# Earlier Wo preparation, re-ordered start of the attention pipeline, and a split final down-projection tile with its output stores

A Trainium2 kernel in raw Bass, reviewed for correctness before it was run.

## The reference

~~~python
import numpy as np
import jax
import jax.numpy as jnp
def _softmax(x, axis=-1):
    return jax.nn.softmax(x, axis=axis)
def _gelu(x):
    return jax.nn.gelu(x, approximate=True)
def _silu(x):
    return jax.nn.silu(x)
def _sigmoid(x):
    return jax.nn.sigmoid(x)
def _layernorm(x, axis=-1, eps=1e-05):
    m = jnp.mean(x, axis=axis, keepdims=True)
    v = jnp.var(x, axis=axis, keepdims=True)
    return (x - m) / jnp.sqrt(v + eps)
def _scatter_add(tgt, idx, src, axis=0):
    return tgt.at[idx].add(src)
def _segment_sum(src, seg, n):
    return jax.ops.segment_sum(src, seg, n)
kernel_name = 'mk_xattn_ffn_d1_seqx_r8_068f8f'
def setup_inputs(seed: int=0):
    np.random.seed(seed)
    _w = jnp.asarray
    def _rec_inputs():
        import jax
        import jax.numpy as jnp
        _rk = jax.random.key(seed)
        x = -0.0005207 + 1.001 * jax.random.normal(jax.random.fold_in(_rk, 1), (8, 128, 512), jnp.float32)
        _lenS = 128 - jax.random.randint(jax.random.fold_in(_rk, 7), (8,), 0, max(1, 128 // 4) + 1, jnp.int32)
        _lenS2 = 128 - jax.random.randint(jax.random.fold_in(_rk, 8), (8,), 0, max(1, 128 // 4) + 1, jnp.int32)
        _ctx_4096P = jax.random.normal(jax.random.fold_in(_rk, 11), (8, 16, 512), jnp.float32)
        _ctx_4096c = jax.random.dirichlet(jax.random.fold_in(_rk, 511), 0.3 * jnp.ones((16,), jnp.float32), (8, 128))
        _ctx_4096t = jnp.einsum('bsk,bkd->bsd', _ctx_4096c, _ctx_4096P)
        _ctx_4096t = _ctx_4096t * jax.lax.rsqrt(jnp.mean(jnp.square(_ctx_4096t)) + 1e-12) * 0.953939
        ctx_4096 = -0.00010331 + 0.999899 * (_ctx_4096t + 0.3 * jax.random.normal(jax.random.fold_in(_rk, 611), (8, 128, 512), jnp.float32))
        return (x, ctx_4096)
    x, ctx_4096 = _rec_inputs()
    def _L0_xattn_setup():
        import jax, jax.numpy as jnp
        import numpy as np
        import math
        HIDDEN = 512
        N_HEADS = 32
        HEAD_DIM = 128
        N_KV_HEADS = 4
        N_GROUPS = N_HEADS // N_KV_HEADS
        key = jax.random.key(seed)
        ks = jax.random.split(key, 6)
        B, NL, S = (8, 64, 512)
        latents = jax.random.normal(ks[0], (B, NL, HIDDEN), dtype=jnp.float32)
        context = jax.random.normal(ks[1], (B, S, HIDDEN), dtype=jnp.float32)
        scale = 1.0 / math.sqrt(HIDDEN)
        Wq = jax.random.normal(ks[2], (HIDDEN, N_HEADS * HEAD_DIM), dtype=jnp.float32) * scale
        Wk = jax.random.normal(ks[3], (HIDDEN, N_KV_HEADS * HEAD_DIM), dtype=jnp.float32) * scale
        Wv = jax.random.normal(ks[4], (HIDDEN, N_KV_HEADS * HEAD_DIM), dtype=jnp.float32) * scale
        Wo = jax.random.normal(ks[5], (N_HEADS * HEAD_DIM, HIDDEN), dtype=jnp.float32) * scale
        return {'latents': latents, 'context': context, 'Wq': Wq, 'Wk': Wk, 'Wv': Wv, 'Wo': Wo}
    _L0_xattn_all = _L0_xattn_setup()
    _L0_xattn_in = {k: v for k, v in _L0_xattn_all.items() if k in ('Wq', 'Wk', 'Wv', 'Wo')}
    del _L0_xattn_all
    def _L0_ffn_setup():
        import jax, jax.numpy as jnp
        import numpy as np
        BLOCK = 32
        WBITS = 4
        ABITS = 16
        def _ste(x, dq):
            return x + jax.lax.stop_gradient(dq - x)
        def block_qdq_weight(w, block=BLOCK, bits=WBITS):
            out_f, in_f = w.shape
            wb = w.reshape(out_f, in_f // block, block)
            qmax = 2 ** (bits - 1) - 1
            scale = jnp.maximum(jnp.max(jnp.abs(wb), axis=-1, keepdims=True) / qmax, 1e-12)
            wq = jnp.clip(jnp.round(wb / scale), -qmax - 1, qmax) * scale
            return _ste(w, wq.reshape(out_f, in_f))
        def act_qdq(x, bits=ABITS):
            qmax = 2 ** bits - 1
            mn = jnp.minimum(jnp.min(x), 0.0)
            mx = jnp.maximum(jnp.max(x), 0.0)
            scale = jnp.maximum((mx - mn) / qmax, 1e-12)
            zp = jnp.clip(jnp.round(-mn / scale), 0, qmax)
            q = jnp.clip(jnp.round(x / scale) + zp, 0, qmax)
            return _ste(x, (q - zp) * scale)
        def fixed_qdq(x, scale, zp=0.0, bits=ABITS):
            qmax = 2 ** bits - 1
            q = jnp.clip(jnp.round(x / scale) + zp, 0, qmax)
            return _ste(x, (q - zp) * scale)
        key = jax.random.key(seed)
        k1, k2, k3, k4 = jax.random.split(key, 4)
        H, I = (512, 1376)
        x = jax.random.normal(k1, (2, 256, H), dtype=jnp.float32)
        w_gate = jax.random.normal(k2, (I, H), dtype=jnp.float32) * H ** (-0.5)
        w_up = jax.random.normal(k3, (I, H), dtype=jnp.float32) * H ** (-0.5)
        w_down = jax.random.normal(k4, (H, I), dtype=jnp.float32) * I ** (-0.5)
        return {'x': x, 'w_gate': w_gate, 'w_up': w_up, 'w_down': w_down}
    _L0_ffn_all = _L0_ffn_setup()
    _L0_ffn_in = {k: v for k, v in _L0_ffn_all.items() if k in ('w_gate', 'w_up', 'w_down')}
    del _L0_ffn_all
    return {'x': x, 'ctx_4096': ctx_4096, 'L0_xattn_Wq': _L0_xattn_in['Wq'], 'L0_xattn_Wk': _L0_xattn_in['Wk'], 'L0_xattn_Wv': _L0_xattn_in['Wv'], 'L0_xattn_Wo': _L0_xattn_in['Wo'], 'L0_ffn_w_gate': _L0_ffn_in['w_gate'], 'L0_ffn_w_up': _L0_ffn_in['w_up'], 'L0_ffn_w_down': _L0_ffn_in['w_down']}
def reference(x, ctx_4096, L0_xattn_Wq, L0_xattn_Wk, L0_xattn_Wv, L0_xattn_Wo, L0_ffn_w_gate, L0_ffn_w_up, L0_ffn_w_down):
    import jax
    import jax.numpy as jnp
    def _L0_xattn_ref(latents, context, Wq, Wk, Wv, Wo):
        import jax, jax.numpy as jnp
        import numpy as np
        import math
        HIDDEN = 512
        N_HEADS = 32
        HEAD_DIM = 128
        N_KV_HEADS = 4
        N_GROUPS = N_HEADS // N_KV_HEADS
        b, q_len, _ = latents.shape
        kv_len = q_len + context.shape[1]
        hidden_states = jnp.concatenate([context, latents], axis=1)
        q = (latents @ Wq).reshape(b, q_len, N_KV_HEADS, N_GROUPS, HEAD_DIM)
        k = (hidden_states @ Wk).reshape(b, kv_len, N_KV_HEADS, HEAD_DIM)
        v = (hidden_states @ Wv).reshape(b, kv_len, N_KV_HEADS, HEAD_DIM)
        scale = 1.0 / math.sqrt(HEAD_DIM)
        scores = jnp.einsum('bqhgd,bkhd->bhgqk', q, k) * scale
        attn = jax.nn.softmax(scores.astype(jnp.float32), axis=-1).astype(q.dtype)
        out = jnp.einsum('bhgqk,bkhd->bqhgd', attn, v)
        out = out.reshape(b, q_len, N_HEADS * HEAD_DIM)
        return out @ Wo
    def _L0_ffn_ref(x, w_gate, w_up, w_down):
        import jax, jax.numpy as jnp
        import numpy as np
        BLOCK = 32
        WBITS = 4
        ABITS = 16
        def _ste(x, dq):
            return x + jax.lax.stop_gradient(dq - x)
        def block_qdq_weight(w, block=BLOCK, bits=WBITS):
            out_f, in_f = w.shape
            wb = w.reshape(out_f, in_f // block, block)
            qmax = 2 ** (bits - 1) - 1
            scale = jnp.maximum(jnp.max(jnp.abs(wb), axis=-1, keepdims=True) / qmax, 1e-12)
            wq = jnp.clip(jnp.round(wb / scale), -qmax - 1, qmax) * scale
            return _ste(w, wq.reshape(out_f, in_f))
        def act_qdq(x, bits=ABITS):
            qmax = 2 ** bits - 1
            mn = jnp.minimum(jnp.min(x), 0.0)
            mx = jnp.maximum(jnp.max(x), 0.0)
            scale = jnp.maximum((mx - mn) / qmax, 1e-12)
            zp = jnp.clip(jnp.round(-mn / scale), 0, qmax)
            q = jnp.clip(jnp.round(x / scale) + zp, 0, qmax)
            return _ste(x, (q - zp) * scale)
        def fixed_qdq(x, scale, zp=0.0, bits=ABITS):
            qmax = 2 ** bits - 1
            q = jnp.clip(jnp.round(x / scale) + zp, 0, qmax)
            return _ste(x, (q - zp) * scale)
        sigmoid_scale = 1.0 / 65536.0
        wg = block_qdq_weight(w_gate)
        wu = block_qdq_weight(w_up)
        wd = block_qdq_weight(w_down)
        xq = act_qdq(x)
        up = act_qdq(jnp.einsum('bsh,ih->bsi', xq, wu))
        gate = act_qdq(jnp.einsum('bsh,ih->bsi', xq, wg))
        sig = fixed_qdq(jax.nn.sigmoid(gate), sigmoid_scale)
        gate = act_qdq(gate * sig)
        o = act_qdq(gate * up)
        return jnp.einsum('bsi,hi->bsh', o, wd)
    x = x + _L0_xattn_ref(_layernorm(x, axis=-1), ctx_4096, L0_xattn_Wq, L0_xattn_Wk, L0_xattn_Wv, L0_xattn_Wo)
    x = x + _L0_ffn_ref(_layernorm(x, axis=-1), L0_ffn_w_gate, L0_ffn_w_up, L0_ffn_w_down)
    return x
_drawn_inputs = setup_inputs
def setup_inputs(seed=0):
    import zlib
    import numpy as np
    out = dict(_drawn_inputs(seed))
    spreads = {}
    factors = {}
    for name, (base, spread) in spreads.items():
        noise = np.random.default_rng([zlib.crc32(name.encode()), seed]).standard_normal(out[name].shape)
        drawn = base * np.exp(spread * noise) if base else spread * noise
        out[name] = jnp.asarray(drawn.astype(out[name].dtype))
    for name, factor in factors.items():
        out[name] = (out[name] * factor).astype(out[name].dtype)
    return out
~~~

## The kernel before

This version passed the check below.

Parts that the change does not touch are left out, as marked.

~~~python
from contextlib import ExitStack
import concourse.bass as bass
from concourse import mybir
F32 = mybir.dt.float32
F16 = mybir.dt.float16
I32 = mybir.dt.int32
ALU = mybir.AluOpType
ACT = mybir.ActivationFunctionType
AX = mybir.AxisListType
P = 128
B, T, H = 8, 128, 512
TOK = B * T
HC = H // P
NG, GH, D = 4, 8, 128
FF = 1376
FT = -(-FF // P)
BLK = 32
QUADS = 16
UNITS = 3 * FT
X_SCALE = 2.0 ** 6
W_SCALE = 2.0 ** 10
QKV_SCALE = 2.0 ** 6
P_SCALE = 2.0 ** 12
PROJ_OUT = QKV_SCALE / (X_SCALE * W_SCALE)
HEAD_OUT = QKV_SCALE / (P_SCALE * QKV_SCALE)
WO_OUT = 1.0 / (QKV_SCALE * W_SCALE)
SCORE = float(D) ** -0.5 / QKV_SCALE ** 2
QMAX = 65535.0
ROUND1 = 1.5 * 2.0 ** 23
SIG_STEPS = 65536.0
WMAX = 7.0
KB = 256
AHEAD = 2
Q_AHEAD = 6
STEPS = NG * QUADS
LATE = STEPS - Q_AHEAD
CAP = QMAX + 0.5 - 2.0 ** -6
SIG_TOP = 11.090339630053647
P_FIRST = 8
OQ_PIECES = [(0, 0, 2), (0, 2, 5), (0, 5, FT)] + [(b, *span) for b in range(1, B) for span in ((0, 5), (5, FT))]
X2_AT = {60: (0, 1), 61: (2, 3), 62: (4, 5), 63: (6,)}
EARLY = 4
SLOT_OF = (5, 9, 13, 25)
WO_AT = (1, 2, 3, 4, 5, 6, 13, 14)
WQ_AT = (7, 8, 8, 9, 10, 10, 11, 11)
# ... lines 46 to 56 left out
def build(nc, x, ctx_t, wq, wk, wv, wo, w_units, w_ready, out):
    stack = ExitStack()
    with stack:
        arena = stack.enter_context(nc.sbuf_tensor("arena", [P, 204 * KB], F32))
# ... lines 61 to 64 left out
        def small(name, shape, dt=F32):
            return stack.enter_context(nc.sbuf_tensor(name, shape, dt))
        def sem(name):
            return stack.enter_context(nc.semaphore(name))
# ... lines 69 to 122 left out
        QX, QG, QU, QP, QO = range(5)
        psum = stack.enter_context(nc.psum_tensor("bank", [P, 8, 512], F32))
        banks = [psum[:, i, :] for i in range(8)]
        SC, OB, YB, QB, WB = 0, 4, 5, 6, 7
# ... lines 127 to 175 left out
        def _(sp):
            for c in range(HC):
                sp.dma_start(wkv_raw[:, 0, c], wk_d[:, c]).then_inc(wk_loaded[c], 16)
                sp.dma_start(ctx_raw[:, c, 0:512], ctx_d[:, c, 0:512]).then_inc(ctx_loaded[c], 16)
            sp.dma_start(ctx_raw[:, :, 512:TOK], ctx_d[:, :, 512:TOK]).then_inc(ctx_loaded[HC], 16)
            sp.dma_start(wkv_raw[:, 1], wv_d).then_inc(wv_loaded, 16)
            sp.dma_start(y, x_d).then_inc(x_loaded, 16)
            def load_wq(n):
                if n >= 2:
                    sp.wait_ge(wq_lo, n - 1)
                sp.dma_start(wq_raw[:, n % 2], wq_d[:, :, n * D:(n + 1) * D]).then_inc(wq_loaded[n % 2], 16)
            def load_wo(n):
                if n >= 2:
                    sp.wait_ge(wo_lo, n - 1)
                sp.dma_start(wo_raw[:, n % 2], wo[n * D:(n + 1) * D, :]).then_inc(wo_loaded[n % 2], 16)
            def load_unit(v):
                if v >= 1:
                    sp.wait_ge(w_norm, v)
                sp.dma_start(f_raw, units_d[:, v, :]).then_inc(f_loaded, 16)
            def store_unit(v):
                sp.wait_ge(w_lo, v + 1)
                sp.dma_start(ready_d[:, v, :], f_out[:, v % 2].rearrange("p r n -> p (r n)")).then_inc(w_stored[v % 2], 16)
            def turn_p(t):
                sp.wait_ge(p_lo, t + 1)
                sp.dma_start_transpose(pt_s[:, t % 2].rearrange("p r c (h t) -> p (r c h) t", h=4),
                                       p_16[:, t % 2].rearrange("p r n -> p (r n)")).then_inc(pt_loaded[t % 2], 16)
            def load_turned(dst, u, loaded):
                sp.dma_start_transpose(dst.rearrange("p r (c n) -> p (r c) n", n=P), w_ready[u]).then_inc(loaded, 16)
            for n in range(2):
                load_wq(n)
                load_wo(n)
            load_unit(0)
            for slot in range(32):
                if 17 < slot <= 23:
                    load_wq(slot - 16)
                if 25 < slot <= 31:
                    load_wo(slot - 24)
                for v in units_in(slot, 4):
                    store_unit(v)
                for v in units_in(slot, 1):
                    load_unit(v + 1)
            turn_p(0)
            for t in range(STEPS):
                for v in units_at(t, 4):
                    store_unit(v)
                for n in wo_at(t - 1):
                    load_wo(n + 2) if (n + 2) % GH >= 2 else None
                for n in wq_at(t - 1):
                    load_wq(n + 2) if (n + 2) % GH >= 2 else None
                if t % QUADS == 5 and t < STEPS - QUADS:
                    load_wq((t // QUADS + 1) * GH)
                    load_wq((t // QUADS + 1) * GH + 1)
# ... lines 228 to 235 left out
                if t == STEPS - QUADS + 1:
                    sp.wait_ge(pv_mm, STEPS - QUADS)
                    for j, s in enumerate(w_stored):
                        sp.wait_ge(s, 16 * ((2 * FT + 1 - j) // 2))
                if STEPS - QUADS + 1 <= t < STEPS - QUADS + 1 + FT:
                    u = t - (STEPS - QUADS + 1)
                    load_turned(wgu[:, u], u, wg_loaded)
                    load_turned(wgu[:, FT + u], FT + u, wu_loaded)
            for j, s in enumerate(w_stored):
                sp.wait_ge(s, 16 * ((UNITS + 1 - j) // 2))
            sp.wait_ge(wo_mm, STEPS)
            for u in range(FT):
                load_turned(wd_s[:, u], 2 * FT + u, wd_loaded)
            for b in range(B):
                sp.wait_ge(y_ready, b + 1)
                sp.dma_start(out_d[:, b, :], y[:, b, :]).then_inc(stored, 16)
            sp.wait_ge(stored, 16 * B)
        @block.tensor
        def _(pe):
            def three(bank, a, b, chunks, start=True, stop=True):
                last = None
                for c in range(chunks):
                    for n, (i, j) in enumerate(((0, 0), (0, 1), (1, 0))):
                        last = nc.tensor.matmul(bank, a(i, c), b(j, c), start=start and c == 0 and n == 0,
                                                stop=stop and c == chunks - 1 and n == 2)
                return last
            def k_tile(slot, n, half, g):
                pe.wait_ge(kv_free, n)
                three(banks[g][:, :], lambda r, c: wkv_s[:, 0, r, c, g * D:(g + 1) * D],
                      lambda r, c: src_t[:, slot, r, c, half * 512:(half + 1) * 512], HC).then_inc(kv_mm, 1)
            def v_tile(slot, n, tile, j):
                pe.wait_ge(kv_free, n)
                three(banks[j][:, :], lambda r, c: src_t[:, slot, r, c, tile * P:(tile + 1) * P],
                      lambda r, c: wkv_s[:, 1, r, c, :], HC).then_inc(kv_mm, 1)
            def transpose_x(b):
                pe.wait_ge(ln_out, b + 1)
                pe.wait_ge(xt_free, b + 1)
                for c in range(HC):
                    mm = nc.tensor.transpose(banks[4 + b % 4][:, c * P:(c + 1) * P], xln[:, b, c * P:(c + 1) * P], ident[:, :])
                mm.then_inc(xt_mm, 1)
            def keep_warm(n):
                for _ in range(n):
                    nc.tensor.matmul(banks[OB][:, :], warm[:, 0:P], warm[:, :], start=True, stop=True)
            pe.wait_ge(warm_set, 1)
            keep_warm(8)
            pe.wait_ge(kv_free, NG)
            for c in range(HC):
                pe.wait_ge(wk_lo, c + 1)
                pe.wait_ge(src_lo, c + 1)
                for g in range(NG):
                    for n, (i, j) in enumerate(((0, 0), (0, 1), (1, 0))):
                        mm = nc.tensor.matmul(banks[g][:, :], wkv_s[:, 0, i, c, g * D:(g + 1) * D], src_t[:, 0, j, c, 0:512],
                                              start=c == 0 and n == 0, stop=c == HC - 1 and n == 2)
                    if c == HC - 1:
                        mm.then_inc(kv_mm, 1)
            pe.wait_ge(src_lo, HC + 1)
            for g in range(NG):
# ... lines 293 to 301 left out
            for i in range(2):
                pe.wait_ge(xt_free, i * 4 + 8)
                for g in range(NG):
                    k_tile(5, i * 4 + 16 + g + 1, i, g)
            def q_head(f, i):
                h, pair = 2 * (f % 4) + i, f % QUADS // 4
                return three(banks[QB + f % 2][:, i * 256:i * 256 + 256],
                             lambda r, c: wq_s[:, r, c, h * D:(h + 1) * D],
                             lambda r, c: src_t[:, 5, r, c, pair * 256:(pair + 1) * 256], HC)
            def q_first(f):
                if f % QUADS < 4:
                    pe.wait_ge(wq_lo, f // QUADS * GH + 2 * (f % QUADS) + 2)
                if f >= 2:
                    pe.wait_ge(q_lo, f - 1)
                q_head(f, 0)
            def q_second(f):
                q_head(f, 1).then_inc(q_mm, 1)
            def scores(t):
                g, k = t // QUADS, t % QUADS
                b, hq, buf = k // 2, k % 2, t // 4 % 2
                if t % 4 < 2:
                    pe.wait_ge(q_lo, t + 2 + t % 4)
                for j in range(2):
                    if t >= 2:
                        pe.wait_ge(exp_out, 4 * t - 6 + 2 * j)
                    for hh in (2 * j, 2 * j + 1):
                        h = hq * 4 + hh
                        o = banks[SC + 2 * (t % 2) + j][:, (hh % 2) * 256:(hh % 2) * 256 + 256].rearrange("p (u t) -> p u t", u=2)
                        for n, (i, r) in enumerate(((0, 0), (0, 1), (1, 0))):
                            mm = nc.tensor.matmul(o, q_s[:, buf, i, h, (b % 2) * P:(b % 2) * P + P],
                                                  kv5[:, g + 1, r, :, b * P:(b + 1) * P], start=n == 0, stop=n == 2)
                mm.then_inc(sc_mm, 1)
            def head_out(t):
                g, b = t // QUADS, t % QUADS // 2
                pe.wait_ge(pt_loaded[t % 2], 16 * (t // 2 + 1))
                for c in range(2):
                    for n, (i, r) in enumerate(((0, 0), (0, 1), (1, 0))):
                        mm = nc.tensor.matmul(banks[OB][:, :], kv[:, g + 1, 2 + i, (c * B + b) * P:(c * B + b + 1) * P],
                                              pt_s[:, t % 2, r, c, :], start=c == 0 and n == 0, stop=c == 1 and n == 2)
                mm.then_inc(pv_mm, 1)
            def project(t):
                par, hq = t // QUADS % 2, t % 2
                if t % QUADS == 0:
                    pe.wait_ge(wo_lo, t // QUADS * GH + GH)
                if hq == 0 and t >= 2:
                    pe.wait_ge(y_add, t // 2)
                pe.wait_ge(o_hi, t + 1)
                for hh in range(4):
                    for r in range(2):
                        nc.tensor.matmul(banks[YB][:, :], o_s[:, 0, hh * P:(hh + 1) * P], wo_s[:, par, r, hq * 4 + hh, :],
                                         start=hq == 0 and hh == 0 and r == 0, stop=False)
                pe.wait_ge(o_lo, t + 1)
                for hh in range(4):
                    mm = nc.tensor.matmul(banks[YB][:, :], o_s[:, 1, hh * P:(hh + 1) * P], wo_s[:, par, 0, hq * 4 + hh, :],
                                          start=False, stop=hq == 1 and hh == 3)
                mm.then_inc(wo_mm, 1)
            def transpose_x2(b):
                pe.wait_ge(ln2_out, b + 1)
                if b >= 2:
                    pe.wait_ge(x2_copied, b - 1)
                for c in range(HC):
                    mm = nc.tensor.transpose(banks[QB + b % 2][:, c * P:(c + 1) * P], xln2[:, b, c * P:(c + 1) * P], ident[:, :])
                mm.then_inc(x2_mm, 1)
            pe.wait_ge(xt_free, 12)
            pe.wait_ge(kv_free, 28)
            for f in range(4):
                q_first(f)
                q_second(f)
                if f == 1:
                    scores(0)
                if f == 3:
                    scores(1)
            for i in range(B):
                if i >= 2:
                    pe.wait_ge(kv_free, 27 + i)
                three(banks[OB + i % 2][:, :], lambda r, c: src_t[:, 5, r, c, i * P:(i + 1) * P],
                      lambda r, c: wkv_s[:, 1, r, c, :], HC).then_inc(kv_mm, 1)
            for f in range(4, Q_AHEAD):
                q_first(f)
                q_second(f)
            pe.wait_ge(kv_free, 36)
            for t in range(STEPS):
                f = t + Q_AHEAD
                if t + AHEAD < STEPS:
                    scores(t + AHEAD)
                for b in X2_AT.get(t, ()):
                    transpose_x2(b)
                if t >= 1:
                    project(t - 1)
                if f < STEPS:
                    q_first(f)
                head_out(t)
                if f < STEPS:
# ... lines 395 to 398 left out
            pe.wait_ge(worst_out, 1)
            nc.tensor.transpose(banks[SC][0:2, 0:P], worst[:, :], ident[:, :]).then_inc(x_turned, 1)
            pe.wait_ge(ones_set, 1)
            pe.wait_ge(x_diag, 1)
            nc.tensor.matmul(banks[SC + 1][:, 0:2], ones[0:2, :], x_worst[0:2, 1:3], start=True, stop=True).then_inc(x_spread, 1)
            keep_warm(12)
            def ffn_part(m, th, t, c, bank):
# ... lines 406 to 409 left out
                return mm
            def gate_tiles(th, first):
                for t in range(first, FT):
                    pe.wait_ge(g_free, th * FT + t + 1)
                    for c in range(HC):
                        mm = ffn_part(0, th, t, c, t % 4)
                    mm.then_inc(g_mm, 1)
            pe.wait_ge(wg_loaded, 16 * FT)
            for c in range(HC):
                pe.wait_ge(xq_lo, c + 1)
                for t in range(3):
                    mm = ffn_part(0, 0, t, c, t)
                    if c == HC - 1:
                        mm.then_inc(g_mm, 1)
            for c in range(HC):
                mm = ffn_part(0, 0, 3, c, 3)
            mm.then_inc(g_mm, 1)
            gate_tiles(0, 4)
            pe.wait_ge(g_free, FT + 1)
            for c in range(HC):
                pe.wait_ge(xq_lo, HC + c + 1)
                mm = ffn_part(0, 1, 0, c, 0)
            mm.then_inc(g_mm, 1)
            gate_tiles(1, 1)
            pe.wait_ge(wu_loaded, 16 * FT)
            for n in range(2 * FT):
                if n == 4:
                    pe.wait_ge(g_free, 2 * FT + 3)
                if n >= 8:
                    pe.wait_ge(u_free, n - 7)
                for c in range(HC):
                    mm = ffn_part(1, n // FT, n % FT, c, UP_BANK(n))
                mm.then_inc(u_mm, 1)
            pe.wait_ge(u_free, 2 * FT)
            pe.wait_ge(worst_out, 5)
            keep_warm(16)
            pe.wait_ge(wd_loaded, 16 * FT)
            for b in range(B):
                if b >= 4:
                    pe.wait_ge(y_ready, b - 3)
                for t in range(FT):
                    for i, (batch, first, end) in enumerate(OQ_PIECES):
                        if batch == b and first == t:
                            pe.wait_ge(oq_lo, i + 1)
                    for m, (h, r) in enumerate(((0, 0), (0, 1), (1, 0))):
                        mm = nc.tensor.matmul(banks[b % 4][:, :], oq[:, h, t, b * P:(b + 1) * P], wd_s[:, t, r, :],
                                              start=t == 0 and m == 0, stop=t == FT - 1 and m == 2)
                mm.then_inc(d_mm, 1)
        @block.scalar
        def _(act):
            def hi(dst, src, scale):
                return nc.scalar.activation(dst, src, ACT.Copy, scale=scale)
            def wq_upper(n):
                act.wait_ge(wq_loaded[n % 2], 16 * (n // 2 + 1))
                hi(wq_s[:, 0, :, n % GH * D:(n % GH + 1) * D], wq_raw[:, n % 2], W_SCALE).then_inc(wq_hi, 1)
            def wo_upper(n):
                act.wait_ge(wo_loaded[n % 2], 16 * (n // 2 + 1))
                hi(wo_s[:, n // GH % 2, 0, n % GH, :], wo_raw[:, n % 2], W_SCALE).then_inc(wo_hi, 1)
            def unit_hi(v):
                act.wait_ge(w_dq, v + 1)
                if v >= 2:
                    act.wait_ge(w_stored[v % 2], 16 * (v // 2))
                hi(f_out[:, v % 2, 0], f_w[:, v % 2], W_SCALE).then_inc(w_hi, 1)
            def k_hi(n, src, half, g, bank):
                act.wait_ge(kv_mm, n)
                at = half * 512 + src * TOK
                hi(kv[:, 1 + g, 0, at:at + 512], banks[bank][:, :], PROJ_OUT).then_inc(kv_hi, 1)
            def v_hi(n, col, bank):
                act.wait_ge(kv_mm, n)
                hi(kv[:, 1:5, 2, col:col + P], banks[bank][:, :].rearrange("p (g d) -> p g d", g=NG), PROJ_OUT).then_inc(kv_hi, 1)
            def xt_upper(b):
                act.wait_ge(xt_mm, b + 1)
                hi(src_t[:, 5, 0, :, b * P:(b + 1) * P], banks[4 + b % 4][:, :].rearrange("p (c t) -> p c t", c=HC),
                   X_SCALE).then_inc(xt_hi, 1)
            def q_upper(f):
                act.wait_ge(q_mm, f + 1)
                head = 2 * (f % 4)
                hi(q_s[:, f // 4 % 2, 0, head:head + 2, :], banks[QB + f % 2][:, :].rearrange("p (h t) -> p h t", h=2),
                   PROJ_OUT).then_inc(q_hi, 1)
            def exps(t):
                if t >= 2:
                    act.wait_ge(p_lo, t - 1)
# ... lines 492 to 506 left out
                act.wait_ge(wk_loaded[c], 16)
                hi(wkv_s[:, 0, 0, c], wkv_raw[:, 0, c], W_SCALE).then_inc(wk_hi, 1)
                act.wait_ge(ctx_loaded[c], 16)
                hi(src_t[:, 0, 0, c, 0:512], ctx_raw[:, c, 0:512], X_SCALE).then_inc(src_hi, 1)
            act.wait_ge(ctx_loaded[HC], 16)
            hi(src_t[:, 0, 0, :, 512:TOK], ctx_raw[:, :, 512:TOK], X_SCALE).then_inc(src_hi, 1)
            act.wait_ge(wv_loaded, 16)
            hi(wkv_s[:, 1, 0], wkv_raw[:, 1], W_SCALE).then_inc(wv_hi, 1)
            for slot in range(32):
                if slot == 24:
                    q_upper(0)
                    q_upper(1)
                    exps(0)
                    q_upper(2)
                    q_upper(3)
                    exps(1)
                if slot < 8:
                    k_hi(slot + 1, 0, slot // 4, slot % 4, slot)
                elif slot < 16:
                    v_hi(slot + 1, (slot - 8) * P, slot % 4)
                    if slot >= 12:
                        xt_upper(2 * (slot - 12))
                        xt_upper(2 * (slot - 12) + 1)
                elif slot < 24:
                    if slot == 16:
                        act.wait_ge(wv_lo, 1)
                    k_hi(slot + 1, 1, (slot - 16) // 4, slot % 4, slot % 4)
                    wq_upper(slot - 16)
                else:
                    v_hi(slot + 1, TOK + (slot - 24) * P, OB + slot % 2)
                    wo_upper(slot - 24)
                for v in units_in(slot, 2):
                    unit_hi(v)
                if slot == 25:
                    p_upper(0)
            for f in range(4, Q_AHEAD):
                q_upper(f)
            for t in range(STEPS):
                f = t + Q_AHEAD
                if t + 1 < STEPS:
                    p_upper(t + 1)
                for v in units_at(t, 2):
                    unit_hi(v)
# ... lines 550 to 606 left out
            def oq_half(i):
                b, first, end = OQ_PIECES[i]
                act.wait_ge(oq_round, i + 1)
                hi(oq[:, 0, first:end, b * P:(b + 1) * P], up_i[:, first:end, b * P:(b + 1) * P], 0.5).then_inc(oq_hi, 1)
            act.wait_ge(q_inv, 5)
            for i, (b, first, end) in enumerate(OQ_PIECES):
                rounded(up_i[:, first:end, b * P:(b + 1) * P], up[:, first:end, b * P:(b + 1) * P], QO).then_inc(oq_round, 1)
                if i >= 1:
                    oq_half(i - 1)
            oq_half(len(OQ_PIECES) - 1)
        @block.vector
        def _(dve):
# ... lines 619 to 630 left out
            dve.wait_ge(stats_set, 1)
            def k_lo(n, src, half, g, bank):
                dve.wait_ge(kv_hi, n)
                at = half * 512 + src * TOK
                lo(kv[:, 1 + g, 1, at:at + 512], banks[bank][:, :], kv[:, 1 + g, 0, at:at + 512], PROJ_OUT).then_inc(kv_free, 1)
            def v_lo(n, col, bank):
                dve.wait_ge(kv_hi, n)
                lo(kv[:, 1:5, 3, col:col + P], banks[bank][:, :].rearrange("p (g d) -> p g d", g=NG),
                   kv[:, 1:5, 2, col:col + P], PROJ_OUT).then_inc(kv_free, 1)
            def xt_lower(b):
                dve.wait_ge(xt_hi, b + 1)
                cols = slice(b * P, (b + 1) * P)
                lo(src_t[:, 5, 1, :, cols], banks[4 + b % 4][:, :].rearrange("p (c t) -> p c t", c=HC), src_t[:, 5, 0, :, cols],
                   X_SCALE).then_inc(xt_free, 1)
            def wq_lower(n):
                dve.wait_ge(wq_hi, n + 1)
                at = slice(n % GH * D, (n % GH + 1) * D)
                lo(wq_s[:, 1, :, at], wq_raw[:, n % 2], wq_s[:, 0, :, at], W_SCALE).then_inc(wq_lo, 1)
            def wo_lower(n):
                dve.wait_ge(wo_hi, n + 1)
                par, j = n // GH % 2, n % GH
                lo(wo_s[:, par, 1, j, :], wo_raw[:, n % 2], wo_s[:, par, 0, j, :], W_SCALE).then_inc(wo_lo, 1)
            def q_lower(f):
                dve.wait_ge(q_hi, f + 1)
                buf, head = f // 4 % 2, 2 * (f % 4)
                lo(q_s[:, buf, 1, head:head + 2, :], banks[QB + f % 2][:, :].rearrange("p (h t) -> p h t", h=2),
                   q_s[:, buf, 0, head:head + 2, :], PROJ_OUT).then_inc(q_lo, 1)
            def maxima(t):
                dve.wait_ge(sc_mm, t + 1)
                s = SC + 2 * (t % 2)
                nc.vector.tensor_reduce(nraw[:, :], psum[:, s:s + 2, :].rearrange("p b (h t) -> p (b h) t", h=2),
                                        AX.X, ALU.max, negate=True).then_inc(nraw_out, 1)
                dve.wait_ge(nraw_out, t + 1)
                nc.vector.tensor_scalar(nmax[:, :], nraw[:, :], SCORE, None, ALU.mult).then_inc(max_out, 1)
            def p_lower(t):
                dve.wait_ge(p_hi, t + 1)
# ... lines 667 to 670 left out
            def unit_scales(v):
# ... lines 672 to 677 left out
                dve.wait_ge(amax_out, v + 1)
                nc.vector.tensor_scalar(wscale[:, s, :], amax[:, s, :], 1.0 / WMAX, 1e-12, ALU.mult, ALU.max).then_inc(wscale_fl, 1)
                dve.wait_ge(wscale_fl, v + 1)
                nc.vector.reciprocal(winv[:, s, :], wscale[:, s, :]).then_inc(wscale_out, 1)
            def unit_round(v):
                w = f_w[:, v % 2, :]
                dve.wait_ge(w_norm, v + 1)
                nc.vector.tensor_scalar(w, w, ROUND1, ROUND1 - WMAX - 1, ALU.add, ALU.max).then_inc(w_clip, 1)
                dve.wait_ge(w_clip, v + 1)
                nc.vector.tensor_scalar(w, w, ROUND1 + WMAX, ROUND1, ALU.min, ALU.subtract).then_inc(w_round, 1)
# ... lines 688 to 693 left out
            def ln2_stats(b):
# ... lines 695 to 698 left out
                dve.wait_ge(ln2_mv, b + 1)
                nc.vector.tensor_scalar(veps[:, b:b + 1], mv[:, b, 1:2], 1e-5, None, ALU.add).then_inc(ln2_var, 1)
                if b == B - 1:
                    y_extremes(b)
            def ln2_apply(b):
                dve.wait_ge(ln2_rstd, b + 1)
                nc.vector.tensor_scalar(xln2[:, b, :], y[:, b, :], mv[:, b, 0:1], rstd[:, b:b + 1], ALU.subtract, ALU.mult).then_inc(ln2_out, 1)
                if b < B - 1:
                    y_extremes(b)
                dve.wait_ge(y_ext_out, b + 1)
                nc.vector.tensor_scalar(stats[:, QX, :, b], y_ext[:, b, :], mv[:, b, 0:1], rstd[:, b:b + 1],
                                        ALU.subtract, ALU.mult).then_inc(x2_stat, 1)
            def add_y(t):
                b = t % QUADS // 2
                dve.wait_ge(wo_mm, t + 1)
                nc.vector.scalar_tensor_tensor(out=y[:, b, :], in0=banks[YB][:, :], scalar=WO_OUT, in1=y[:, b, :],
                                               op0=ALU.mult, op1=ALU.add).then_inc(y_add, 1)
            for c in range(HC):
                dve.wait_ge(wk_hi, c + 1)
# ... lines 718 to 724 left out
            for slot in range(32):
                if slot == 8:
                    for b in range(B):
                        dve.wait_ge(ln_stat, b + 1)
                        nc.vector.bn_aggr(mv[:, b, :], bn[:, b, :]).then_inc(ln_mv, 1)
                    dve.wait_ge(ln_mv, B)
                    nc.vector.tensor_scalar(veps[:, :], mv[:, :, 1], 1e-5, None, ALU.add).then_inc(ln_var, 1)
                    dve.wait_ge(ln_rstd, 1)
                    for b in range(B):
                        nc.vector.tensor_scalar(xln[:, b, :], y[:, b, :], mv[:, b, 0:1], rstd[:, b:b + 1],
                                                ALU.subtract, ALU.mult).then_inc(ln_out, 1)
                if slot == 24:
                    q_lower(0)
                    q_lower(1)
                    maxima(0)
                    q_lower(2)
                    reciprocals(0)
                    q_lower(3)
                    maxima(1)
                if slot < 8:
                    k_lo(slot + 1, 0, slot // 4, slot % 4, slot)
                    if slot == 0:
                        dve.wait_ge(x_loaded, 16)
                    nc.vector.bn_stats(bn[:, slot, :], y[:, slot, :]).then_inc(ln_stat, 1)
                elif slot < 16:
                    v_lo(slot + 1, (slot - 8) * P, slot % 4)
                    if slot >= 12:
                        xt_lower(2 * (slot - 12))
                        xt_lower(2 * (slot - 12) + 1)
                elif slot < 24:
                    k_lo(slot + 1, 1, (slot - 16) // 4, slot % 4, slot % 4)
                    wq_lower(slot - 16)
                else:
                    v_lo(slot + 1, TOK + (slot - 24) * P, OB + slot % 2)
                    wo_lower(slot - 24)
                if slot == 25:
                    reciprocals(1)
                if slot == 26:
                    p_lower(0)
                for v in units_in(slot, 0):
                    unit_scales(v)
                for v in units_in(slot, 1):
                    unit_round(v)
                for v in units_in(slot, 3):
                    unit_lo(v)
            for f in range(4, Q_AHEAD):
                q_lower(f)
            for t in range(STEPS):
                f = t + Q_AHEAD
# ... lines 774 to 814 left out
            def quantiser(q, floor, sign=1.0):
# ... lines 816 to 822 left out
                chain(nc.vector.tensor_scalar(c[:, 0:1], c[:, 5:6], ROUND1, c[:, 11:12], ALU.add, ALU.add))
                nc.vector.tensor_scalar(c[:, 7:8], c[:, 0:1], -CAP, CAP, ALU.min, ALU.add).then_inc(q_inv, 1)
            def scale_of(q, worth):
                chain(nc.vector.tensor_scalar(qc[:, q, 3:4], qc[:, q, 2:3], worth, 1.0 / QMAX, ALU.mult, ALU.mult))
# ... lines 827 to 833 left out
            dve.wait_ge(x_top, 1)
            nc.vector.tensor_scalar(x_worst[0:2, 1:3], ident[0:2, 0:2], x_worst[0:2, 0:1], None, ALU.mult).then_inc(x_diag, 1)
            dve.wait_ge(x_spread, 1)
            chain(nc.vector.tensor_copy(worst_all[:, :], banks[SC + 1][:, 0:2]))
# ... lines 838 to 858 left out
            dve.wait_ge(top_round, 1)
            nc.vector.tensor_scalar(top[:, 1:2], top_i[:, 0:1], qc[:, QG, 3:4], SIG_TOP, ALU.mult, ALU.min).then_inc(top_arg, 1)
            def sigmoid_input(t):
                dve.wait_ge(g_round, t + 1)
                if t >= 4:
                    dve.wait_ge(gs_out, t - 3)
                nc.vector.tensor_scalar(sig[:, t % 4, :], gate_i[:, t, :], qc[:, QG, 3:4], SIG_TOP, ALU.mult, ALU.min).then_inc(g_arg, 1)
            def gate_product(t):
                dve.wait_ge(sig_round, t + 1)
                nc.vector.tensor_tensor_reduce(gate[:, t, :], sig_i[:, t % 4, :], gate_i[:, t, :], -1.0, 0.0,
                                               ALU.mult, ALU.max, stats[:, QP, 1, t:t + 1]).then_inc(gs_out, 1)
            sigmoid_input(0)
            chain(nc.vector.tensor_scalar(qc[:, QG, 10:11], qc[:, QG, 3:4], 1.0 / SIG_STEPS, None, ALU.mult))
            floor_of(QP, qc[:, QG, 10:11])
            for t in range(FT):
# ... lines 874 to 878 left out
                if t == 2:
                    dve.wait_ge(top_step, 2)
                    nc.vector.tensor_tensor(stats[:, QP, 0, 0:1], top_i[:, 3:4], top_i[:, 0:1], ALU.mult).then_inc(top_out, 1)
            gate_product(FT - 1)
            dve.wait_ge(top_out, 1)
# ... lines 884 to 898 left out
            def product(t):
                dve.wait_ge(u_round, t + 1)
                dve.wait_ge(p_round, t + 1)
                nc.vector.tensor_tensor_reduce(up[:, t, :], up_i[:, t, :], gate_i[:, t, :], 1.0, 0.0, ALU.mult, ALU.max,
                                               stats[:, QO, 0, t:t + 1]).then_inc(o_prod, 1)
            product(0)
            for t in range(FT):
                if t + 1 < FT:
                    product(t + 1)
                dve.wait_ge(o_prod, t + 1)
                nc.vector.tensor_reduce(stats[:, QO, 1, t:t + 1], up[:, t, :], AX.X, ALU.min, negate=True).then_inc(o_stat, 1)
            dve.wait_ge(o_stat, FT)
            worst_of(QO, FT)
            dve.wait_ge(worst_red, 4)
            quantiser(QO, qc[:, QO, 1:2])
            scale_of(QO, qc[:, QU, 10:11])
            chain(nc.vector.tensor_scalar(qc[:, QO, 9:10], qc[:, QO, 3:4], 2.0 / W_SCALE, None, ALU.mult))
            for i in range(len(OQ_PIECES) + 4):
                if i < len(OQ_PIECES):
                    b, first, end = OQ_PIECES[i]
                    cols = slice(b * P, (b + 1) * P)
                    dve.wait_ge(oq_hi, i + 1)
                    lo(oq[:, 1, first:end, cols], up_i[:, first:end, cols], oq[:, 0, first:end, cols], 0.5).then_inc(oq_lo, 1)
                if i >= 6 and i % 2 == 0:
                    d = (i - 6) // 2
                    dve.wait_ge(d_mm, d + 1)
                    nc.vector.scalar_tensor_tensor(out=y[:, d, :], in0=banks[d % 4][:, :], scalar=qc[:, QO, 9:10], in1=y[:, d, :],
                                                   op0=ALU.mult, op1=ALU.add).then_inc(y_ready, 1)
        @block.gpsimd
        def _(pool):
            nc.gpsimd.memset(ident[:, :], 0.0).then_inc(ident_set, 1)
            nc.gpsimd.memset(warm[:, :], 0.0).then_inc(warm_set, 1)
            pool.wait_ge(ident_set, 1)
            nc.gpsimd.affine_select(out=ident[:, :], in_=ident[:, :], compare_op=ALU.not_equal, fill=1.0, base=0,
                                    pattern=[[-1, P]], channel_multiplier=1).then_inc(ident_set, 1)
            def normalise(t):
                pool.wait_ge(rsum_out, t + 1)
                for hh in range(4):
                    done = nc.gpsimd.tensor_scalar(p_s[:, t % 2, :, hh, :], p_s[:, t % 2, :, hh, :], rsum[:, t % 2, hh:hh + 1], P_SCALE,
                                                   ALU.mult, ALU.mult)
                done.then_inc(norm_out, 1)
            def wq_upper(n):
# ... lines 941 to 943 left out
                nc.gpsimd.tensor_scalar(wq_s[:, 0, :, j * D:(j + 1) * D], wq_raw[:, j % 2], W_SCALE, 1.0,
                                        ALU.mult, ALU.mult).then_inc(wq_hi, 1)
            def blocks(ap):
                return ap.rearrange("p (n k) -> p n k", k=BLK)
            def spread(scales):
                return scales.unsqueeze(2).to_broadcast([P, H // BLK, BLK])
            def unit_normalise(v):
                s = v % 2
                pool.wait_ge(wscale_out, v + 1)
                if v >= 2:
                    pool.wait_ge(w_lo, v - 1)
                nc.gpsimd.tensor_tensor(blocks(f_w[:, s, :]), blocks(f_raw), spread(winv[:, s, :]), ALU.mult).then_inc(w_norm, 1)
            def unit_dequantise(v):
                w = blocks(f_w[:, v % 2, :])
                pool.wait_ge(w_round, v + 1)
                nc.gpsimd.tensor_tensor(w, w, spread(wscale[:, v % 2, :]), ALU.mult).then_inc(w_dq, 1)
            def ln2_root(b):
                pool.wait_ge(ln2_var, b + 1)
# ... lines 962 to 992 left out
def kernel(**inputs):
# ... lines 994 to 1015 left out
    for name, a in laid_out.items():
        arrays[f"in_{name}"] = _np.ascontiguousarray(a)
        args.append(nc.dram_tensor(f"in_{name}", a.shape, _mybir.dt.from_np(a.dtype), kind="ExternalInput").ap())
    args.append(nc.dram_tensor("w_ready", (UNITS, P, 2 * H), F16, kind="Internal").ap())
    args.append(nc.dram_tensor("out_0", (B, T, H), F32, kind="ExternalOutput").ap())
# ... lines 1021 to 1024 left out
~~~

## The change

The change trims idle time at three places. Wo loads and their hi/lo splits move from slots 24–31 to slots 16–23, beside the Wq work. The first query tiles, scores and x value tiles are interleaved so that TensorE starts queries before the last K tiles are drained, and the single `kv_free` barrier before the step loop becomes two narrower waits. The last batch's down projection is computed, added to `y` and stored in two 256-column halves, so that the tail of the first half overlaps the matmuls of the second.

~~~diff
--- before.py
+++ after.py
@@ -207,10 +207,9 @@
             load_unit(0)
             for slot in range(32):
                 if 17 < slot <= 23:
                     load_wq(slot - 16)
-                if 25 < slot <= 31:
-                    load_wo(slot - 24)
+                    load_wo(slot - 16)
                 for v in units_in(slot, 4):
                     store_unit(v)
                 for v in units_in(slot, 1):
                     load_unit(v + 1)
@@ -245,12 +244,16 @@
                 sp.wait_ge(s, 16 * ((UNITS + 1 - j) // 2))
             sp.wait_ge(wo_mm, STEPS)
             for u in range(FT):
                 load_turned(wd_s[:, u], 2 * FT + u, wd_loaded)
-            for b in range(B):
+            for b in range(B - 1):
                 sp.wait_ge(y_ready, b + 1)
                 sp.dma_start(out_d[:, b, :], y[:, b, :]).then_inc(stored, 16)
-            sp.wait_ge(stored, 16 * B)
+            for half in range(2):
+                sp.wait_ge(y_ready, B + half)
+                sp.dma_start(out_d[:, B - 1, half * 256:half * 256 + 256],
+                             y[:, B - 1, half * 256:half * 256 + 256]).then_inc(stored, 16)
+            sp.wait_ge(stored, 16 * (B + 1))
         @block.tensor
         def _(pe):
             def three(bank, a, b, chunks, start=True, stop=True):
                 last = None
@@ -276,9 +279,9 @@
             def keep_warm(n):
                 for _ in range(n):
                     nc.tensor.matmul(banks[OB][:, :], warm[:, 0:P], warm[:, :], start=True, stop=True)
             pe.wait_ge(warm_set, 1)
-            keep_warm(8)
+            keep_warm(10)
             pe.wait_ge(kv_free, NG)
             for c in range(HC):
                 pe.wait_ge(wk_lo, c + 1)
                 pe.wait_ge(src_lo, c + 1)
@@ -332,16 +335,20 @@
                                                   kv5[:, g + 1, r, :, b * P:(b + 1) * P], start=n == 0, stop=n == 2)
                 mm.then_inc(sc_mm, 1)
             def head_out(t):
                 g, b = t // QUADS, t % QUADS // 2
+                if t == 0:
+                    pe.wait_ge(kv_free, 35)
                 pe.wait_ge(pt_loaded[t % 2], 16 * (t // 2 + 1))
                 for c in range(2):
                     for n, (i, r) in enumerate(((0, 0), (0, 1), (1, 0))):
                         mm = nc.tensor.matmul(banks[OB][:, :], kv[:, g + 1, 2 + i, (c * B + b) * P:(c * B + b + 1) * P],
                                               pt_s[:, t % 2, r, c, :], start=c == 0 and n == 0, stop=c == 1 and n == 2)
                 mm.then_inc(pv_mm, 1)
             def project(t):
                 par, hq = t // QUADS % 2, t % 2
+                if t == 0:
+                    pe.wait_ge(kv_free, 36)
                 if t % QUADS == 0:
                     pe.wait_ge(wo_lo, t // QUADS * GH + GH)
                 if hq == 0 and t >= 2:
                     pe.wait_ge(y_add, t // 2)
@@ -361,26 +368,28 @@
                     pe.wait_ge(x2_copied, b - 1)
                 for c in range(HC):
                     mm = nc.tensor.transpose(banks[QB + b % 2][:, c * P:(c + 1) * P], xln2[:, b, c * P:(c + 1) * P], ident[:, :])
                 mm.then_inc(x2_mm, 1)
-            pe.wait_ge(xt_free, 12)
-            pe.wait_ge(kv_free, 28)
-            for f in range(4):
-                q_first(f)
-                q_second(f)
-                if f == 1:
-                    scores(0)
-                if f == 3:
-                    scores(1)
-            for i in range(B):
+            def x_value_tile(i):
                 if i >= 2:
                     pe.wait_ge(kv_free, 27 + i)
                 three(banks[OB + i % 2][:, :], lambda r, c: src_t[:, 5, r, c, i * P:(i + 1) * P],
                       lambda r, c: wkv_s[:, 1, r, c, :], HC).then_inc(kv_mm, 1)
+            pe.wait_ge(xt_free, 12)
+            for f in range(3):
+                q_first(f)
+                q_second(f)
+            pe.wait_ge(kv_free, 28)
+            scores(0)
+            q_first(3)
+            q_second(3)
+            x_value_tile(0)
+            scores(1)
+            for i in range(1, B):
+                x_value_tile(i)
             for f in range(4, Q_AHEAD):
                 q_first(f)
                 q_second(f)
-            pe.wait_ge(kv_free, 36)
             for t in range(STEPS):
                 f = t + Q_AHEAD
                 if t + AHEAD < STEPS:
                     scores(t + AHEAD)
@@ -446,16 +455,18 @@
             pe.wait_ge(wd_loaded, 16 * FT)
             for b in range(B):
                 if b >= 4:
                     pe.wait_ge(y_ready, b - 3)
-                for t in range(FT):
-                    for i, (batch, first, end) in enumerate(OQ_PIECES):
-                        if batch == b and first == t:
-                            pe.wait_ge(oq_lo, i + 1)
-                    for m, (h, r) in enumerate(((0, 0), (0, 1), (1, 0))):
-                        mm = nc.tensor.matmul(banks[b % 4][:, :], oq[:, h, t, b * P:(b + 1) * P], wd_s[:, t, r, :],
-                                              start=t == 0 and m == 0, stop=t == FT - 1 and m == 2)
-                mm.then_inc(d_mm, 1)
+                parts = ((0, 512),) if b < B - 1 else ((0, 256), (256, 512))
+                for at, to in parts:
+                    for t in range(FT):
+                        for i, (batch, first, end) in enumerate(OQ_PIECES):
+                            if batch == b and first == t:
+                                pe.wait_ge(oq_lo, i + 1)
+                        for m, (h, r) in enumerate(((0, 0), (0, 1), (1, 0))):
+                            mm = nc.tensor.matmul(banks[b % 4][:, at:to], oq[:, h, t, b * P:(b + 1) * P], wd_s[:, t, r, at:to],
+                                                  start=t == 0 and m == 0, stop=t == FT - 1 and m == 2)
+                    mm.then_inc(d_mm, 1)
         @block.scalar
         def _(act):
             def hi(dst, src, scale):
                 return nc.scalar.activation(dst, src, ACT.Copy, scale=scale)
@@ -515,12 +526,11 @@
             for slot in range(32):
                 if slot == 24:
                     q_upper(0)
                     q_upper(1)
+                    q_upper(2)
                     exps(0)
-                    q_upper(2)
                     q_upper(3)
-                    exps(1)
                 if slot < 8:
                     k_hi(slot + 1, 0, slot // 4, slot % 4, slot)
                 elif slot < 16:
                     v_hi(slot + 1, (slot - 8) * P, slot % 4)
@@ -531,11 +541,13 @@
                     if slot == 16:
                         act.wait_ge(wv_lo, 1)
                     k_hi(slot + 1, 1, (slot - 16) // 4, slot % 4, slot % 4)
                     wq_upper(slot - 16)
+                    wo_upper(slot - 16)
                 else:
                     v_hi(slot + 1, TOK + (slot - 24) * P, OB + slot % 2)
-                    wo_upper(slot - 24)
+                    if slot == 24:
+                        exps(1)
                 for v in units_in(slot, 2):
                     unit_hi(v)
                 if slot == 25:
                     p_upper(0)
@@ -735,13 +747,12 @@
                                                 ALU.subtract, ALU.mult).then_inc(ln_out, 1)
                 if slot == 24:
                     q_lower(0)
                     q_lower(1)
+                    q_lower(2)
                     maxima(0)
-                    q_lower(2)
                     reciprocals(0)
                     q_lower(3)
-                    maxima(1)
                 if slot < 8:
                     k_lo(slot + 1, 0, slot // 4, slot % 4, slot)
                     if slot == 0:
                         dve.wait_ge(x_loaded, 16)
@@ -753,11 +764,13 @@
                         xt_lower(2 * (slot - 12) + 1)
                 elif slot < 24:
                     k_lo(slot + 1, 1, (slot - 16) // 4, slot % 4, slot % 4)
                     wq_lower(slot - 16)
+                    wo_lower(slot - 16)
                 else:
                     v_lo(slot + 1, TOK + (slot - 24) * P, OB + slot % 2)
-                    wo_lower(slot - 24)
+                    if slot == 24:
+                        maxima(1)
                 if slot == 25:
                     reciprocals(1)
                 if slot == 26:
                     p_lower(0)
@@ -920,11 +933,13 @@
                     dve.wait_ge(oq_hi, i + 1)
                     lo(oq[:, 1, first:end, cols], up_i[:, first:end, cols], oq[:, 0, first:end, cols], 0.5).then_inc(oq_lo, 1)
                 if i >= 6 and i % 2 == 0:
                     d = (i - 6) // 2
-                    dve.wait_ge(d_mm, d + 1)
-                    nc.vector.scalar_tensor_tensor(out=y[:, d, :], in0=banks[d % 4][:, :], scalar=qc[:, QO, 9:10], in1=y[:, d, :],
-                                                   op0=ALU.mult, op1=ALU.add).then_inc(y_ready, 1)
+                    parts = ((0, 512),) if d < B - 1 else ((0, 256), (256, 512))
+                    for n, (at, to) in enumerate(parts):
+                        dve.wait_ge(d_mm, d + n + 1)
+                        nc.vector.scalar_tensor_tensor(out=y[:, d, at:to], in0=banks[d % 4][:, at:to], scalar=qc[:, QO, 9:10],
+                                                       in1=y[:, d, at:to], op0=ALU.mult, op1=ALU.add).then_inc(y_ready, 1)
         @block.gpsimd
         def _(pool):
             nc.gpsimd.memset(ident[:, :], 0.0).then_inc(ident_set, 1)
             nc.gpsimd.memset(warm[:, :], 0.0).then_inc(warm_set, 1)
~~~

## The check

The check is the build for the chip, then a run in the instruction-level simulator with its race detector on. The run must end, and the outputs must be finite and agree with the reference within bounds. The ways it can end:

A. it passes
B. a data race: two accesses to the same memory (SBUF, PSUM or DRAM) that nothing orders, a PSUM bank conflict among them
C. a semaphore race: a wait that different increments can meet, or an increment or clear that is not ordered with a wait and can change what the wait sees
D. deadlock or hang: instructions wait on each other for ever, whether the build finds the cycle, the simulator stops, or the run times out
E. NaN or inf turns up in an output or on the way
F. wrong values: finite, but they differ from the reference by more than the check allows
G. a read of memory that was never written or still holds another tile's data, or an access out of bounds
H. the build refuses the kernel: no space, an operand or instruction that the hardware rules do not allow, or a check of the builder such as low-precision accumulation
I. the chip stops the program with an error

## The review, before the run

**Split last tile (least trusted).** For `b = 7` TensorE runs two groups, both in `banks[b % 4]`, which is bank 3.
- The first group writes columns 0–255 and raises `d_mm` to 8. The second group then starts at once in columns 256–511, 11 × 3 = 33 matmuls of N = 256.
- VectorE passes `dve.wait_ge(d_mm, d + n + 1)` at 8 and reads `banks[d % 4][:, at:to]`, columns 0–255 of bank 3, on all 128 partitions.
- Nothing makes the second group wait for that read. The only wait is `pe.wait_ge(y_ready, b - 3)`, which is 4 and was met by batch 3. So a TensorE write and a VectorE read of one bank and the same quadrants are unordered.
- They also overlap in time: 33 × about 107 ns is about 3.5 µs of writes, against a read of well under 1 µs that starts as the first group ends.
- The bytes are disjoint, but the Trainium skill's PSUM page says that disjoint columns of one bank × quadrant still collide, and that software must guard by bank.
- The rest of the visible kernel guards by whole bank. `scores` waits for `exp_out` `4 * t - 6 + 2 * j`, exactly both heads of one bank. The spread matmul uses `SC + 1`, not `SC`.

**Written-bits in bank 3.** The second group's `start` clears bits over the whole bank, but the first group is finished and its data stays. `q_head(f, 0)` and `q_head(f, 1)` already share a bank this way. Safe.

**Tail counts.** `y_ready` reaches 7 + 2 = 9. SP waits for 1..7, then 8 and 9. `stored` gets 9 × 16 and the wait is `16 * (B + 1)` = 144. `d_mm` reaches 9 and VectorE waits for 8 and 9. Safe.

**Wo moved to slots 16–23.**
- `load_wo(n)` for n = 2..7 waits for `wo_lo` n − 1, met by `wo_lower(n - 2)` two slots earlier. Loads 0 and 1 are issued at the start. No cycle.
- The arena layout is not shown, so `wo_s` may overlay early buffers. By slot 16 ScalarE has waited for `kv_mm` 16 (ctx reads done), `xt_mm` 8 (`xln` read) and `wv_lo` (raw weights consumed).
- Only the K weights in `wkv_s[:, 0]` are live in slots 16–23 but not later. An overlay on them looks unlikely from the sizes. A small risk remains.

**Query and score start.** `kv_free` begins with an offset of 4, since slot 16 waits for 17 where bank 0 needs 13 drains.
- q0 to q2 use banks 6 and 7, last used by x transposes 6 and 7, covered by `xt_free` 12. They do not need `kv_free` 28. `scores(0)` writes banks 0 and 1 and still follows that wait.
- q2 waits for `q_lo` 1, met by `q_lower(0)` at the head of slot 24. All K tiles are already issued, so slots 20–23 can drain.
- ScalarE: `q_upper` 0, 1, 2, `exps(0)`, `q_upper(3)`, `v_hi(25)`, `exps(1)`.
- VectorE: `q_lower` 0, 1, 2, `maxima(0)`, `reciprocals(0)`, `q_lower(3)`, `v_lo(25)`, `maxima(1)`.
- TensorE: q2, `scores(0)`, q3, value tile 0, `scores(1)`, which waits for `q_lo` 4. Every wait is met by earlier work, so there is no deadlock.
- `nmax` is rewritten by `maxima(1)` only after `reciprocals(0)`, as before.

**Replaced barrier.** Bank 4's last value tile is i = 6 (slot 30), drained at `kv_free` 4 + 31 = 35, which `head_out(0)` waits for. Bank 5's is i = 7, drained at 36, which `project(0)` waits for. `head_out(0)` and `head_out(1)` read value tile 0 only. Batch 7 is read at t = 14, after 36. Safe.

**keep_warm(10).** It adds two zero matmuls into bank 4, in TensorE order before any other use. Safe.

**Numerics and shapes.** The accumulation order per output column is unchanged, and the slices are all [128, 256]. Safe.

Everything is closed except bank 3 in the final batch. A checker that orders PSUM accesses only by bytes would let it through.

Chances: A 0.24, B 0.68, C 0.01, D 0.02, E 0.005, F 0.015, G 0.01, H 0.01, I 0.01.

Forecast: B

## The result

The version failed with a data race.

~~~text
PsumBankConflict: PSUM bank conflict (core 0): DVE READ(bank) and the earlier PE WRITE(bank) both use PSUM bank 3, partitions 0-31, and nothing orders them: the earlier instruction is PE instruction #4768 and engine DVE is only synchronized with PE instructions through #4748. Two engines may not access one 2048-byte PSUM bank within the same 32-partition quadrant at the same time, reads included and whether or not their bytes overlap (here partitions 0-127 on PE and 0-127 on DVE): the bank is one single-ported RAM per partition and the hardware does not arbitrate. On trn2 the NEFF runs to completion and NRT reports TRAINIUM_NC_ERROR_TYPE_PSUM_COLLISION (NRT_EXEC_COMPLETED_WITH_ERR, code 1004), a colliding read can return corrupted data and a colliding Activation or DVE write is mostly dropped; measured for every pairing of a PE write, an Activation read or write and a DVE read or write in one block, clean across quadrants and across banks. Order the two with a semaphore wait, or put them on different banks. (neuron-cc's scheduler fences such pairs, in a pass concourse does not run; Tile serializes the accesses to each PSUM bank.)
Prior Instruction I-5877 :  PE Matmult out=[dt.float32@bank_set+1792:[[4096, 128], [1, 256]]] in=[dt.float16@arena_set+82688:[[104448, 128], [1, 256]], dt.float16@arena_set+60288:[[104448, 128], [1, 128]]] start_tensor_calc=False stop_tensor_calc=False tile_size=(128, 128) tile_position=(0, 0) 
Current Instruction I-9235 : DVE TensorScalarPtr wait:S[d_mm]>=8 out=[dt.float32@arena_set+51712:[[52224, 128], [1, 256]]] in=[dt.float32@bank_set+1536:[[4096, 128], [1, 256]], dt.float32@qc_set+57:[[60, 128], [1, 1]], dt.float32@arena_set+51712:[[52224, 128], [1, 256]]] op0=AluOpType.mult reverse0=False op1=AluOpType.add reverse1=False apply_transpose=False is_tensor_scalar_addr=False is_scalar_tensor_tensor=True is_tensor_tensor_scan=False negate_second_output=False  update:S[y_ready]++1
~~~

## The repair

A later version passed the same check. Against the failing version:

~~~diff
--- before.py
+++ after.py
@@ -451,25 +451,25 @@
                 mm.then_inc(u_mm, 1)
             pe.wait_ge(u_free, 2 * FT)
             pe.wait_ge(worst_out, 5)
             keep_warm(16)
             pe.wait_ge(wd_loaded, 16 * FT)
             for b in range(B):
                 if b >= 4:
                     pe.wait_ge(y_ready, b - 3)
                 parts = ((0, 512),) if b < B - 1 else ((0, 256), (256, 512))
-                for at, to in parts:
+                for k, (at, to) in enumerate(parts):
                     for t in range(FT):
                         for i, (batch, first, end) in enumerate(OQ_PIECES):
                             if batch == b and first == t:
                                 pe.wait_ge(oq_lo, i + 1)
                         for m, (h, r) in enumerate(((0, 0), (0, 1), (1, 0))):
-                            mm = nc.tensor.matmul(banks[b % 4][:, at:to], oq[:, h, t, b * P:(b + 1) * P], wd_s[:, t, r, at:to],
+                            mm = nc.tensor.matmul(banks[b % 4 + 4 * k][:, at:to], oq[:, h, t, b * P:(b + 1) * P], wd_s[:, t, r, at:to],
                                                   start=t == 0 and m == 0, stop=t == FT - 1 and m == 2)
                     mm.then_inc(d_mm, 1)
         @block.scalar
         def _(act):
             def hi(dst, src, scale):
                 return nc.scalar.activation(dst, src, ACT.Copy, scale=scale)
             def wq_upper(n):
                 act.wait_ge(wq_loaded[n % 2], 16 * (n // 2 + 1))
                 hi(wq_s[:, 0, :, n % GH * D:(n % GH + 1) * D], wq_raw[:, n % 2], W_SCALE).then_inc(wq_hi, 1)
@@ -931,19 +931,19 @@
                     b, first, end = OQ_PIECES[i]
                     cols = slice(b * P, (b + 1) * P)
                     dve.wait_ge(oq_hi, i + 1)
                     lo(oq[:, 1, first:end, cols], up_i[:, first:end, cols], oq[:, 0, first:end, cols], 0.5).then_inc(oq_lo, 1)
                 if i >= 6 and i % 2 == 0:
                     d = (i - 6) // 2
                     parts = ((0, 512),) if d < B - 1 else ((0, 256), (256, 512))
                     for n, (at, to) in enumerate(parts):
                         dve.wait_ge(d_mm, d + n + 1)
-                        nc.vector.scalar_tensor_tensor(out=y[:, d, at:to], in0=banks[d % 4][:, at:to], scalar=qc[:, QO, 9:10],
+                        nc.vector.scalar_tensor_tensor(out=y[:, d, at:to], in0=banks[d % 4 + 4 * n][:, at:to], scalar=qc[:, QO, 9:10],
                                                        in1=y[:, d, at:to], op0=ALU.mult, op1=ALU.add).then_inc(y_ready, 1)
         @block.gpsimd
         def _(pool):
             nc.gpsimd.memset(ident[:, :], 0.0).then_inc(ident_set, 1)
             nc.gpsimd.memset(warm[:, :], 0.0).then_inc(warm_set, 1)
             pool.wait_ge(ident_set, 1)
             nc.gpsimd.affine_select(out=ident[:, :], in_=ident[:, :], compare_op=ALU.not_equal, fill=1.0, base=0,
                                     pattern=[[-1, P]], channel_multiplier=1).then_inc(ident_set, 1)
             def normalise(t):
~~~

## Which parts matter

Each of these was run through the same check:

- only the part of the repair at lines 460 to 460 (from `for at, to in parts:`) of the failing version: failed with a data race, as before
- only the part of the repair at lines 940 to 940 (from `nc.vector.scalar_tensor_tensor(out=y[:, d, at:to], in0=banks[d % 4][:,`) of the failing version: failed with a data race, as before
- the repair without its part at lines 466 to 466 (from `mm = nc.tensor.matmul(banks[b % 4][:, at:to], oq[:, h, t, b * P:(b + 1`) of the failing version: failed with a data race, as before
- the repair without its part at lines 940 to 940 (from `nc.vector.scalar_tensor_tensor(out=y[:, d, at:to], in0=banks[d % 4][:,`) of the failing version: gave wrong values ("output 0 (8, 128, 512): relative error 1.852e-01 (under 2e-2 is asked for); farthest at (7, 100, 387): 1.7149617671966553 for -5.001950263977051")

## Why

**The fault.** The change splits the last batch's down projection into two column halves but leaves both in one PSUM bank. On TensorE, `parts` is `((0, 256), (256, 512))` for b = 7, and both groups write `banks[b % 4][:, at:to]`. Since 7 % 4 = 3, that is bank 3 both times.

VectorE then runs `dve.wait_ge(d_mm, d + n + 1)` and reads `banks[d % 4][:, at:to]`. With d = 7 and n = 0 the wait is for 8.

**Order of events.**
- Batches 0 to 6 raise `d_mm` to 7. The first half of batch 7 raises it to 8.
- TensorE goes straight on to columns 256–511 of bank 3. Its only wait for a VectorE read of PSUM in this batch is `pe.wait_ge(y_ready, b - 3)`, which is `y_ready` ≥ 4. That covers the drain of batch 3 from the bank, not the read of the first half.
- The other waits in the group are on `oq_lo`, and the first half has already met them.
- VectorE passes its wait at 8 and reads columns 0–255 of bank 3 while the second group is free to write there.

**The message matches.** A bank is 512 fp32 wide. The read at `bank_set+1536` is 3 × 512, bank 3 column 0, under `wait:S[d_mm]>=8`. The write at `bank_set+1792` is 3 × 512 + 256, the second half. VectorE is "only synchronized with PE instructions through #4748", and the write is #4768, later in TensorE's stream. That matmul has `start_tensor_calc=False stop_tensor_calc=False`, so it lies inside its group.

Before the change each batch was one group and one read, and banks were re-used four batches apart behind `y_ready`. The conflict is therefore new.

**What the repair does.** `banks[b % 4 + 4 * k]` puts the second half in bank 7, and VectorE reads it from `banks[d % 4 + 4 * n]`. During the second group the first half's read has bank 3 to itself. The second read waits for `d_mm` 9, when the writes to bank 7 are done. For b < 7 the index `k` is 0 and nothing changes. The up-projection drains come earlier, behind `pe.wait_ge(u_free, 2 * FT)`, and the repaired version passed. This is a cure: the overlap in one bank is gone.

**Which lines.**
- `for k, (at, to) in enumerate(parts):` only supplies `k`. Alone it left the race.
- The matmul destination, together with `k`, removes the race. Without it the race stays; with it but without the VectorE line, the run reached the comparison.
- The VectorE line is needed for values. Without it the second add reads bank 3 columns 256–511, which, by the code, still hold batch 3's sums. The farthest error, at (7, 100, 387), is in batch 7 and in that half.

The moved Wo work, the re-ordered query start, the two narrower `kv_free` waits, `keep_warm(10)` and the split stores all remain in the version that passed. They have nothing to do with this failure.

**Not settled.** A wait for `y_ready` 8 before the second group would also order the pair, at the price of the overlap; not run. How long the two accesses overlap on silicon is not shown.

## On a chip

Harm on a chip is to be expected: the Trainium skill's page "PSUM — Partial Sum Buffer" reports that a TensorE write and a VectorE read overlapping in one bank and quadrant raise `PSUM_COLLISION` (status 1004) even at disjoint columns, and that colliding reads mostly return wrong data. Here that read feeds `y[:, 7, 0:256]`, so part of the last batch's output could be corrupted. This rests on that page and the tool message; this kernel was not run on a chip.

## The review in hindsight

The review was right, in both the place and the letter. The deciding step was to evaluate the bank index and the only bank guard for b = 7 (the `oq_lo` waits guard `oq`): "The only wait is `pe.wait_ge(y_ready, b - 3)`, which is 4 and was met by batch 3." It then set the disjoint column ranges aside because the hardware conflict goes by bank and quadrant, and it pointed to the kernel's own habit of guarding by whole bank in `scores`.

It also kept the accumulation bits apart from the collision. It judged that the second group's `start` does no harm to the finished first half, so it did not turn a real race into a forecast of wrong values.

One detail is looser than the evidence: the read "starts as the first group ends". The message names a write 20 TensorE instruction numbers past the last synchronised one and gives no times, so the moment of the read is not shown. The conclusion does not depend on it, because the missing order is enough. Its chance of a bad overlay from the moved Wo work was left small, and the repaired version, which keeps that move, passed.

## What to carry to other kernels

When one matmul group is split into column pieces so that one piece can drain while the next is computed, give the pieces different PSUM banks, or make TensorE wait for the drain. The Trainium skill's PSUM page sets the guard by bank and quadrant, so disjoint columns do not help. Change the writer's bank and the reader's bank together: here, moving only the writer ended the race but gave wrong values from old sums. Recheck the old bank-reuse wait too, because it protects the previous tenant's drain and says nothing of a second group in the same bank. Check as well that every earlier use of a newly taken bank is ordered before the first write to it.
